# A change to a kernel

A Trainium2 kernel in raw Bass. Each change is traced through the code before it is run; then its result is given, and at the end why.

## The inputs

From the reference program:

~~~python
kernel_name = 'mk_conv_attn_hybrid_d2_conv_nchw256_r2_8e67aa'
~~~

The reference program's inputs, by name, type and shape:

~~~text
x: float32 [2, 128, 32, 32]
L0_conv_gn_weight: float32 [128]
L0_conv_gn_bias: float32 [128]
L0_conv_qkv_weight: float32 [384, 128]
L0_conv_out_weight: float32 [128, 128]
L0_conv_out_bias: float32 [128]
L1_attn_Wk: float32 [128, 128]
L1_attn_bk: float32 [128]
L1_attn_Wq: float32 [128, 128]
L1_attn_bq: float32 [128]
L1_attn_Wv: float32 [128, 128]
L1_attn_bv: float32 [128]
L1_attn_Wr: float32 [128, 128]
L1_attn_br: float32 [128]
L1_ffn_Wr: float32 [128, 8]
L1_ffn_br: float32 [8]
L1_ffn_ln_g: float32 [8, 128]
L1_ffn_ln_b: float32 [8, 128]
L1_ffn_W1: float32 [8, 128, 512]
L1_ffn_b1: float32 [8, 512]
L1_ffn_W2: float32 [8, 512, 128]
L1_ffn_b2: float32 [8, 128]
~~~

## The kernel

This version passes the check below. Parts that the changes do not touch are left out, as marked.

~~~python
import concourse.bass as bass
from concourse import mybir
from contextlib import ExitStack
from math import sqrt
def build_program(nc, x, gn_weight, gn_bias, qkv_weight, out_weight, out_bias, Wk, bk, Wq, bq, Wv, bv, Wr, br,
                  router_w, router_b, ln_g, ln_b, W1, b1, W2, b2, out):
    f32, f32r = mybir.dt.float32, mybir.dt.float32r
    i32, u32 = mybir.dt.int32, mybir.dt.uint32
    ALU, ACT, AX = mybir.AluOpType, mybir.ActivationFunctionType, mybir.AxisListType.X
    B, C, H_, W_ = x.shape
    L = H_ * W_
    P = 128
    J = L // P
    HALF = 512
    HEADS0, HD = 4, 32
    PAIRS = HEADS0 // 2
    UNITS = B * PAIRS
    QT, KT = L // P, L // P
    STEPS = 2 * KT
    SCORE_SCALE = 1.0 / sqrt(C)
    HEADS1, HK = 8, 16
    E, D, HID = W1.shape
# ... lines 23 to 31 stand in the diff
    with ctx:
        base = nc.sbuf_base
        room = [0]
        ctx.enter_context(nc.sbuf_tensor("slab", [P, 208 * 1024 - 512], mybir.dt.uint8))
        start = (base + 31) // 32 * 32
        def at(name, shape, dt, offset):
            size = 4
            for n in shape[1:]:
                size *= n
            return nc.alloc_sbuf_tensor_at(name, list(shape), dt, offset=start + offset), offset + size
        def sb(name, shape, dt=f32):
            t, end = at(name, shape, dt, room[0])
            room[0] = (end + 31) // 32 * 32
            return t
        def sem(name):
            return ctx.enter_context(nc.semaphore(name))
        w1 = sb("w1", [P, E, HID])
        bias1 = sb("bias1", [P, E, HID])
        w2 = sb("w2", [P, E, HC, D])
        bias2 = sb("bias2", [P, E, D])
        wT = sb("wT", [P, 8, P])
        vcol = sb("vcol", [P, 5 + 2 * E])
# ... lines 54 to 56 left out
        ident = sb("ident", [P, P])
        ones = sb("ones", [P, P])
# ... lines 59 to 67 left out
        t2 = sb("t2", [P, B, J, P])
# ... lines 69 to 72 left out
        wrow = attn[:, 0, :].rearrange("p (j c) -> p j c", j=8)
# ... lines 74 to 78 left out
        Qs = sb("Qs", [P, B, HEADS0, L], f32r)
        Ks = sb("Ks", [P, B, HEADS0, L], f32r)
# ... lines 81 to 90 left out
        XR, o = at("XR", [P, 2, P], f32, stack_at)
        XTT, o = at("XTT", [P, 2, P], f32, o)
        H1, o = at("H1", [P, 2, HID], f32, o)
# ... lines 94 to 101 stand in the diff
        gtmp = sb("gtmp", [P, B, 4])
        ve = sb("ve", [P, 2 + 3 * B, J])
# ... lines 104 to 113 stand in the diff
        qst = sb("qst", [P, J, HEADS1, 3])
        lg = sb("lg", [P, J, E])
# ... lines 116 to 119 left out
        wts = sb("wts", [P, B, J, 2])
# ... lines 121 to 126 left out
        tab = sb("tab", [1, B, TILES], i32)
        assert start + room[0] <= nc.sbuf_usable_end
        ps = ctx.enter_context(nc.psum_tensor("ps", [P, 8 * HALF], f32))
        def bank(i, n=1):
            return ps[:, i * HALF:(i + n) * HALF]
        ld_x = [sem(f"ld_x{b}") for b in range(B)]
# ... lines 133 to 142 stand in the diff
        dve_chain, pool_chain, act_chain = sem("dve_chain"), sem("pool_chain"), sem("act_chain")
# ... lines 144 to 150 stand in the diff
        qkv_ready, hi_ready, qk_split, v_sb = sem("qkv_ready"), sem("hi_ready"), sem("qk_split"), sem("v_sb")
        slot_ready, slot_used = sem("slot_ready"), sem("slot_used")
        mhl_ready, mrow_ready = sem("mhl_ready"), sem("mrow_ready")
        st_ready, exp_done, pv_done, o_used = sem("st_ready"), sem("exp_done"), sem("pv_done"), sem("o_used")
        proj_ready, t_sb, F_ready = sem("proj_ready"), sem("t_sb"), sem("F_ready")
        keys_ready, kneg_ready, ek_ready = sem("keys_ready"), sem("kneg_ready"), sem("ek_ready")
        qv_ready, qv_sb = sem("qv_ready"), sem("qv_sb")
        ekT_ready, ekT_sb = sem("ekT_ready"), sem("ekT_sb")
        qsub_ready, qexp_ready, qn_ready = sem("qsub_ready"), sem("qexp_ready"), sem("qn_ready")
        ctx_ready, ct_sb, m1_ready, m1_sb = sem("ctx_ready"), sem("ct_sb"), sem("m1_ready"), sem("m1_sb")
        qT_ready, qT_sb, att_ready, n2_ready = sem("qT_ready"), sem("qT_sb"), sem("att_ready"), sem("n2_ready")
        n2T_ready, n2T_sb, lg_ready = sem("n2T_ready"), sem("n2T_sb"), sem("lg_ready")
        lsub_ready, lexp_ready = sem("lsub_ready"), sem("lexp_ready")
        mask_ready, cum_ready, slots_ready, tab_ready = sem("mask_ready"), sem("cum_ready"), sem("slots_ready"), sem("tab_ready")
        x2_ready = sem("x2_ready")
        xT_ready, xT_sb, h_ready, h_sb = sem("xT_ready"), sem("xT_sb"), sem("h_ready"), sem("h_sb")
        g_ready, gT_ready, gT_sb = sem("g_ready"), sem("gT_ready"), sem("gT_sb")
        y_ready, y_sb = sem("y_ready"), sem("y_sb")
        mix_ready, outT_ready, out_sb = sem("mix_ready"), sem("outT_ready"), sem("out_sb")
        def head(u, hd):
            return 2 * (u % PAIRS) + hd
# ... lines 172 to 183 stand in the diff
                for s in range(LOOP_FROM, LOOP_FROM + 2):
                    step(s, turn)
            for s in range(LOOP_TO, LAST):
                step(s, 0)
        def is_tile(t):
            return 0 <= t < TILES
        block = ctx.enter_context(nc.Block())
# ... lines 191 to 199 stand in the diff
                rows += 1
# ... lines 201 to 210 stand in the diff
                sp.wait_ge(qk_split, 2 * b + 2)
                for hd in range(2):
                    n = head(u, hd)
                    rows = slice(n * HD, (n + 1) * HD)
                    for st, parts in ((Qs, (q_hi, q_hi, q_lo)), (Ks, (k_hi, k_lo, k_hi))):
# ... lines 216 to 238 stand in the diff
                    t = s + 2 * turn
                    if is_tile(s):
                        p = parity(b, s)
# ... lines 242 to 264 stand in the diff
            def link(ins):
                chain[0] += 1
                ins.then_inc(pool_chain, 1)
                pool.wait_ge(pool_chain, chain[0])
# ... lines 269 to 281 left out
            def rsqrt(i):
                n = 1 if i < B else J
                pool.wait_ge(var_ready, i + 1)
                nc.gpsimd.tensor_tensor(rstd[:, i, 0:n], ve[:, i, 0:n], minus_half[:, 0:n], ALU.pow).then_inc(rstd_ready, 1)
# ... lines 286 to 304 left out
            def scatter(b):
                pool.wait_ge(slots_ready, b + 1)
                pool.wait_ge(x2_ready, b + 1)
                for j in range(J):
                    for w in range(2):
                        pool.indirect_dma_start(xs[b][:, :], bass.IndirectOffsetOnAxis(ap=slots[:, b, w, j:j + 1], axis=0),
                                                X2[:, b, j, :], None).then_inc(scattered[b], 16)
# ... lines 312 to 340 stand in the diff
                                 ACT.Copy).then_inc(wT_sb, 1)
            def split(b):
# ... lines 343 to 346 left out
                nc.scalar.activation(q_hi[:, :], bank(4, 2), ACT.Copy, scale=SCORE_SCALE).then_inc(hi_ready, 1)
                act.wait_ge(qkv_ready, 3 * b + 2)
                nc.scalar.activation(k_hi[:, :], bank(6, 2), ACT.Copy).then_inc(hi_ready, 1)
                act.wait_ge(qkv_ready, 3 * b + 3)
                nc.scalar.activation(vT[:, b, :, :].rearrange("p t c -> p (t c)"), bank(2, 2), ACT.Copy).then_inc(v_sb, 1)
            def exps(u, step):
                s = u * STEPS + step
                act.wait_ge(st_ready, s + 1)
                if s >= 3:
                    act.wait_ge(pv_done, s - 2)
                nc.scalar.activation(probs[:, s % 3, :], bank(2 + 2 * (s % 2), 2), ACT.Exp).then_inc(exp_done, 1)
# ... lines 358 to 364 left out
            def a_keyT(b):
                act.wait_ge(ekT_ready, b + 1)
                nc.scalar.activation(xn[:, 1, :], bank(0, 2), ACT.Copy).then_inc(ekT_sb, 1)
            def a_query_exp(b):
# ... lines 369 to 371 left out
            def a_queryT(b):
                act.wait_ge(qT_ready, b + 1)
                nc.scalar.activation(QT_sb[:, :], bank(0, 2), ACT.Copy).then_inc(qT_sb, 1)
            def a_tokenT(b):
                act.wait_ge(n2T_ready, b + 1)
                nc.scalar.activation(QT_sb[:, :], bank(0, 2), ACT.Copy).then_inc(n2T_sb, 1)
# ... lines 378 to 392 stand in the diff
                    if is_tile(s):
                        p = parity(b, s)
                        act.wait_ge(h_sb, n + 1)
                        if TILES * b + s >= 2:
                            act.wait_ge(gT_ready, n - 1)
                        nc.scalar.activation(G[:, p, :], H1[:, p, :], ACT.Gelu).then_inc(g_ready, 1)
                    if is_tile(s - 1):
                        p = parity(b, s - 1)
# ... lines 401 to 417 stand in the diff
            pe.wait_ge(ld_vec, 16 * 7)
            n = 5 + 2 * E
            nc.tensor.transpose(ps[:, 2 * HALF:2 * HALF + n], vrow, ident[0:n, 0:n]).then_inc(vcol_ready, 1)
            pe.wait_ge(ld_wqkv, 16 * HEADS0)
            pe.wait_ge(ld_w, 16 * 5)
# ... lines 423 to 425 left out
            def group_stats(b):
                for i in range(2):
# ... lines 428 to 431 left out
                    src = gmv[:, b, 0:1] if i == 0 else gtmp[:, b, 1:2]
                    nc.tensor.matmul(ps[:, HALF + 2 * b + i:HALF + 2 * b + i + 1], gmat[:, :], src,
                                     start=True, stop=True).then_inc(gn_out, 1)
            def qkv(b):
# ... lines 436 to 446 left out
                    pe.wait_ge(v_sb, b)
                for t in range(KT):
# ... lines 449 to 478 stand in the diff
                    pe.wait_ge(v_sb, B)
                    pe.wait_ge(qk_split, 2 * B)
                    pe.wait_ge(ones_in, 16)
                for hd in range(2):
                    n = head(u, hd)
                    last = nc.tensor.matmul(bank(2 + 2 * (s % 2) + hd), Ks[0:STACK, b, n, kt * P:(kt + 1) * P],
                                            Qs[0:STACK, b, n, qh * HALF:(qh + 1) * HALF], start=True, stop=True)
                last.then_inc(st_ready, 1)
            def values(u, step):
                s = u * STEPS + step
                b, qh, kt = u // PAIRS, step // KT, step % KT
                o = 2 * u + qh
                pe.wait_ge(exp_done, s + 1)
                if kt == 0 and o >= 2:
                    pe.wait_ge(o_used, o - 1)
                for i in range(4):
                    n = head(u, i % 2)
                    w = vT[:, b, kt, n * HD:(n + 1) * HD] if i < 2 else ones[:, 0:HD]
                    last = nc.tensor.matmul(bank(6 + o % 2)[i * HD:(i + 1) * HD, :], w,
                                            probs[:, s % 3, (i % 2) * HALF:(i % 2 + 1) * HALF],
                                            start=kt == 0, stop=kt == KT - 1)
                last.then_inc(pv_done, 1)
            def t_project(b):
                pe.wait_ge(o_used, 4 * b + 4)
                pe.wait_ge(resid_ready, b + 1)
# ... lines 504 to 510 stand in the diff
                    last = nc.tensor.matmul(o, X[:, b, j::J], ident[:, :], start=False, stop=True)
                last.then_inc(proj_ready, 1)
            def t_keys(b):
# ... lines 514 to 518 left out
            def t_query_value(b):
# ... lines 520 to 550 left out
            def t_tokenT(b):
# ... lines 552 to 555 left out
            def t_logits(b):
# ... lines 557 to 561 left out
            def t_counts(b):
                pe.wait_ge(mask_ready, b + 1)
                m = mask[:, :, :].rearrange("p e j -> p (e j)")
# ... lines 565 to 658 stand in the diff
            def link(ins):
                chain[0] += 1
                ins.then_inc(dve_chain, 1)
                dve.wait_ge(dve_chain, chain[0])
            dve.wait_ge(vcol_ready, 1)
            nc.vector.tensor_copy(vcol[:, :], ps[:, 2 * HALF:2 * HALF + 5 + 2 * E]).then_inc(vcol_sb, 1)
# ... lines 665 to 689 left out
            def split(b):
                dve.wait_ge(hi_ready, 2 * b + 1)
                nc.vector.scalar_tensor_tensor(q_lo[:, :], bank(4, 2), SCORE_SCALE, q_hi[:, :].bitcast(f32), ALU.mult,
# ... lines 693 to 702 stand in the diff
                dve.wait_ge(slot_used, g)
                link(nc.vector.tensor_reduce(negm[:, :, :], pm[:, :, :, :], AX, ALU.max, negate=True))
                link(nc.vector.tensor_copy(mhl[:, :, 0, :], negm[:, :, :]))
# ... lines 706 to 716 stand in the diff
                dve.wait_ge(pv_done, u * STEPS + (qh + 1) * KT)
                if o:
                    dve.wait_ge(o_used, o)
                link(nc.vector.reciprocal(rec[:, :], bank(6 + o % 2)[64:128, :]))
                nc.vector.tensor_tensor(attn[64 * pair:64 * pair + 64, b, qh * HALF:(qh + 1) * HALF],
                                        bank(6 + o % 2)[0:64, :], rec[:, :], ALU.mult).then_inc(o_used, 1)
# ... lines 723 to 760 left out
            def v_context(b):
                dve.wait_ge(ctx_ready, b + 1)
                nc.vector.tensor_tensor(CT, ps[:, 0:P], bmask[:, :], ALU.mult).then_inc(ct_sb, 1)
# ... lines 764 to 766 left out
                nc.vector.tensor_scalar_mul(M1, ps[:, HALF:HALF + P], ksum[:, 1:2]).then_inc(m1_sb, 1)
            def v_attend(b):
                dve.wait_ge(att_ready, b + 1)
                t = t2[:, b, :, :].rearrange("p j c -> p (j c)")
                link(nc.vector.scalar_tensor_tensor(t, bank(0, 2), br_c, t, ALU.add, ALU.add))
# ... lines 772 to 778 stand in the diff
                def spread(i):
                    return lst2[:, :, i].unsqueeze(2).broadcast_to([P, J, E])
# ... lines 781 to 797 left out
                for w in range(2):
                    last = nc.vector.tensor_tensor(hot[:, w, :, :], iota_e[:, :].unsqueeze(2).broadcast_to([P, E, J]),
# ... lines 800 to 805 stand in the diff
                                                  seg[:, :, :].rearrange("p e j -> p (e j)"),
                                                  tot.rearrange("p e j -> p (e j)"), 0.0, ALU.mult, ALU.add))
# ... lines 808 to 820 left out
                nc.vector.tensor_copy(slots[:, b, :, :], slotf[:, :, :]).then_inc(slots_ready, 1)
                link(nc.vector.tensor_tensor(cmp, t_iota[:, :, :],
# ... lines 823 to 868 stand in the diff
                    n = TILES * b + s + 2 * turn
# ... lines 870 to 913 stand in the diff
_OUT = ((2, 128, 32, 32), 'float32')
# ... lines 915 to 930 left out
~~~

## The check

Each version is built for the chip and then run in the instruction-level simulator with its race detector on. The run must end, and the outputs must be finite and agree with the reference within bounds. A version can fail by a data race, a semaphore race, a deadlock, NaN or inf, wrong values, a read of memory that it has not written, or a refusal by the build. The simulator fills memory that was never written with NaN and refuses most reads of bytes that still belong to an earlier tile. The race detector takes semaphore waits and drains, with what follows from them, as order. Queue order serves between TensorE's matmuls and transposes, except in the row-tile case below; on another engine it does not order a compute instruction's write after an earlier compute instruction's read, whatever the distance. It also counts as data races, when nothing orders them, two engines on one PSUM bank and 32-partition quadrant, reads included; two matmuls from different row tiles of one tiling mode into one bank and quadrant; and two Pool instructions in which different Q7 cores both read or both write the same 16 partitions, the cores being counted from each operand's start partition. A wait on an engine's compute instruction covers its earlier compute instructions. Most reads of SBUF or PSUM bytes last written under another tensor's name are refused, padding included.

## Change 1, to the kernel above

~~~diff
--- before.py
+++ after.py
@@ -23,9 +23,13 @@
     HC = HID // P
     TILES = (2 * L + E * (P - 1)) // P
     EPS = 1e-5
+    STORE_LAG = 5
+    GROUPS = J // 2
     SPLIT = 3 * HD
     STACK = SPLIT + 2
-    RING = 2 * 2 * QT + 1
+    QH = QT // 2
+    RING = 2 * 2 * QH + 1
+    SLOTS = 2 * UNITS * RING
     xs = [nc.dram_tensor(f"expert_in_{b}", (TILES * P, D), f32).ap() for b in range(B)]
     ys = [nc.dram_tensor(f"expert_out_{b}", (TILES * P, D), f32).ap() for b in range(B)]
     ctx = ExitStack()
@@ -94,8 +98,8 @@
         G, o = at("G", [P, 2, HID], f32, o)
         GT, o = at("GT", [P, 2, HC, P], f32, o)
         Y, o = at("Y", [P, 2, D], f32, o)
-        YG, o = at("YG", [P, 2 * J, D], f32, o)
-        OUT, o = at("OUT", [P, L], f32, o)
+        YG, o = at("YG", [P, B, 2 * J, D], f32, o)
+        OUT, o = at("OUT", [P, B, L], f32, o)
         assert o <= stack_at + 2 * B * HEADS0 * L * 4
         gst = sb("gst", [P, B, 2, 6])
         gmv = sb("gmv", [P, B, 2])
@@ -104,10 +108,10 @@
         rstd = sb("rstd", [P, 2 + 3 * B, J])
         lst = sb("lst", [P, J, 6])
         lmv = sb("lmv", [P, J, 2])
-        pm = sb("pm", [P, 2, QT, 2])
-        negm = sb("negm", [P, 2, QT])
-        mhl = sb("mhl", [P, 2, 2, QT], f32r)
-        mrow = sb("mrow", [4 * QT, P], f32r)
+        pm = sb("pm", [P, 2, QH, 2])
+        negm = sb("negm", [P, 2, QH])
+        mhl = sb("mhl", [P, 2, 2, QH], f32r)
+        mrow = sb("mrow", [4 * QH, P], f32r)
         rec = sb("rec", [64, HALF])
         kneg = sb("kneg", [P, 2])
         ksum = sb("ksum", [P, 2])
@@ -133,10 +137,10 @@
         ld_wqkv, ld_w, ld_vec, ld_rows = sem("ld_wqkv"), sem("ld_w"), sem("ld_vec"), sem("ld_rows")
         ld_w1, ld_b1, ld_w2, ld_b2 = sem("ld_w1"), sem("ld_b1"), sem("ld_w2"), sem("ld_b2")
         stack_in = [sem(f"stack_in{u}") for u in range(UNITS)]
-        mrow_in = [sem(f"mrow_in{u}") for u in range(UNITS)]
+        mrow_in = [sem(f"mrow_in{u}_{h}") for u in range(UNITS) for h in range(2)]
         ones_in, xs_zeroed = sem("ones_in"), sem("xs_zeroed")
         scattered = [sem(f"scattered{b}") for b in range(B)]
-        gathered = [sem(f"gathered{b}") for b in range(B)]
+        gathered = [[sem(f"gathered{b}_{g}") for g in range(J // 2)] for b in range(B)]
         x_in = [sem("x_in_even"), sem("x_in_odd")]
         y_out = [sem("y_out_even"), sem("y_out_odd")]
         stored = sem("stored")
@@ -144,7 +148,7 @@
         ident_ready, consts_ready = sem("ident_ready"), sem("consts_ready")
         wT_ready, wT_sb = sem("wT_ready"), sem("wT_sb")
         vcol_ready, vcol_sb = sem("vcol_ready"), sem("vcol_sb")
-        bias_ready, bias_done, w1_scaled = sem("bias_ready"), sem("bias_done"), sem("w1_scaled")
+        bias_done, bias_added, w1_scaled = sem("bias_done"), sem("bias_added"), sem("w1_scaled")
         gn_in, gn_out = sem("gn_in"), sem("gn_out")
         var_ready, rstd_ready = sem("var_ready"), sem("rstd_ready")
         xn_ready, resid_ready = sem("xn_ready"), sem("resid_ready")
@@ -172,12 +176,25 @@
         LOOP_FROM, TURNS = 4, (TILES - 5) // 2
         LOOP_TO = LOOP_FROM + 2 * TURNS
         LAST = TILES + 2
+        def slots_by(s):
+            return min(SLOTS, RING + -(-(SLOTS - RING) * s // (2 * STEPS)))
+        BIAS_AT = {2 * STEPS + i: (2 * i, 2 * i + 1) for i in range(E // 2)}
+        LAYER1_AT = {2 * STEPS + 4: "project", 42: "keys", 44: "query_value", 47: "keyT", 49: "context",
+                     51: "queryT", 53: "attend", 61: "tokenT", 63: "logits"}
+        LAYER1_AT_TILE = {0: "project", 3: "keys", 5: "query_value", 7: "keyT", 9: "context", 11: "queryT",
+                          12: "attend", 17: "tokenT", 19: "logits", 21: "counts"}
         def parity(b, t):
             return (TILES * b + t) % 2
         def earlier(b, t, p):
             n = TILES * b + t
             return (n + 1 - p) // 2
-        def expert_steps(engine, b, step):
+        def expert_steps(engine, b, step, layer1):
+            if b == 0:
+                for s in range(LAST):
+                    step(s, 0)
+                    for part in layer1.get(LAYER1_AT_TILE.get(s), []):
+                        part(1)
+                return
             for s in range(LOOP_FROM):
                 step(s, 0)
             with engine.Fori(0, TURNS) as turn:
@@ -191,9 +208,6 @@
         @block.sync
         def _(sp):
             sp.dma_start(X[:, 0, :], x[0].rearrange("c h w -> c (h w)")).then_inc(ld_x[0], 16)
-            for n in range(HEADS0):
-                src = qkv_weight[n * SPLIT:(n + 1) * SPLIT, :].rearrange("(s i) c -> i s c", s=3)
-                sp.dma_start(wrow[n * HD:(n + 1) * HD, 0:3, :], src).then_inc(ld_wqkv, 16)
             rows = 0
             for v in (gn_weight, gn_bias, out_bias, bk, br):
                 sp.dma_start(vrow[rows:rows + 1, :], v.rearrange("(a c) -> a c", a=1)).then_inc(ld_vec, 16)
@@ -201,10 +215,10 @@
             for v in (ln_g, ln_b):
                 sp.dma_start(vrow[rows:rows + E, :], v).then_inc(ld_vec, 16)
                 rows += E
-            for n, w in enumerate((out_weight, Wq, Wv, Wk, Wr)):
-                sp.dma_start(wrow[:, 3 + n, :], w).then_inc(ld_w, 16)
             sp.dma_start(X[:, 1, :], x[1].rearrange("c h w -> c (h w)")).then_inc(ld_x[1], 16)
-            sp.dma_start(w1[:, :, :], W1.rearrange("e d h -> d e h")).then_inc(ld_w1, 16)
+            sp.wait_ge(consts_ready, 1)
+            sp.dma_start(Ks[SPLIT:STACK, :, :, :].bitcast(f32).rearrange("s b n (t q) -> s (b n t) q", q=P),
+                         ones[:, :]).then_inc(ones_in, 16)
             def stacks(u):
                 b = u // PAIRS
                 sp.wait_ge(hi_ready, 2 * b + 2)
@@ -216,23 +230,29 @@
                         for r, part in enumerate(parts):
                             sp.dma_start(st[r * HD:(r + 1) * HD, b, n, :].bitcast(f32),
                                          part[rows, :].bitcast(f32)).then_inc(stack_in[u], 16)
-            def max_rows(u):
-                b = u // PAIRS
-                sp.wait_ge(mrow_ready, u + 1)
+            def max_rows(u, qh):
+                b, k = u // PAIRS, 2 * u + qh
+                sp.wait_ge(mrow_ready, k + 1)
                 for hd in range(2):
-                    sp.dma_start(Qs[SPLIT:STACK, b, head(u, hd), :].bitcast(f32).rearrange("s (t q) -> s t q", t=QT),
-                                 mrow[hd * 2 * QT:(hd + 1) * 2 * QT, :].bitcast(f32)).then_inc(mrow_in[u], 16)
-            sp.wait_ge(consts_ready, 1)
-            sp.dma_start(Ks[SPLIT:STACK, :, :, :].bitcast(f32).rearrange("s b n (t q) -> s (b n t) q", q=P),
-                         ones[:, :]).then_inc(ones_in, 16)
+                    dst = Qs[SPLIT:STACK, b, head(u, hd), qh * HALF:(qh + 1) * HALF]
+                    sp.dma_start(dst.bitcast(f32).rearrange("s (t q) -> s t q", t=QH),
+                                 mrow[hd * 2 * QH:(hd + 1) * 2 * QH, :].bitcast(f32)).then_inc(mrow_in[k], 16)
             stacks(0)
             stacks(1)
+            max_rows(0, 0)
             stacks(2)
             stacks(3)
+            sp.dma_start(w1[:, :, :], W1.rearrange("e d h -> d e h")).then_inc(ld_w1, 16)
+            max_rows(0, 1)
+            sp.dma_start(bias1[:, :, :].rearrange("p e h -> p (e h)"),
+                         b1.rearrange("(a e) h -> a (e h)", a=1).broadcast_to([P, E * HID])).then_inc(ld_b1, 16)
+            max_rows(1, 0)
             for e in range(E):
                 sp.dma_start(w2[:, e, :, :], W2[e].rearrange("(c p) d -> p c d", p=P)).then_inc(ld_w2, 16)
-            for u in range(UNITS):
-                max_rows(u)
+            sp.dma_start(bias2[:, :, :].rearrange("p e h -> p (e h)"),
+                         b2.rearrange("(a e) h -> a (e h)", a=1).broadcast_to([P, E * D])).then_inc(ld_b2, 16)
+            for k in range(3, 2 * UNITS):
+                max_rows(k // 2, k % 2)
             def expert_io(b):
                 sp.wait_ge(scattered[b], 16 * 2 * J)
                 def step(s, turn):
@@ -242,23 +262,24 @@
                         if TILES * b + s >= 2:
                             sp.wait_ge(xT_ready, TILES * b - 1 + t)
                         sp.dma_start(XR[:, p, :], xs[b][bass.ts(t, P), :]).then_inc(x_in[p], 16)
-                    if is_tile(s - 3):
-                        p = parity(b, s - 3)
-                        sp.wait_ge(y_sb, TILES * b + t - 2)
-                        sp.dma_start(ys[b][bass.ts(t - 3, P), :], Y[:, p, :]).then_inc(y_out[p], 16)
-                for s in range(3):
+                    if is_tile(s - STORE_LAG):
+                        p = parity(b, s - STORE_LAG)
+                        sp.wait_ge(y_sb, TILES * b + t - STORE_LAG + 1)
+                        sp.dma_start(ys[b][bass.ts(t - STORE_LAG, P), :], Y[:, p, :]).then_inc(y_out[p], 16)
+                turns = (TILES - STORE_LAG) // 2
+                for s in range(STORE_LAG):
                     step(s, 0)
-                with sp.Fori(0, (TILES - 3) // 2) as turn:
-                    for s in (3, 4):
+                with sp.Fori(0, turns) as turn:
+                    for s in range(STORE_LAG, STORE_LAG + 2):
                         step(s, turn)
-                for s in range(3 + 2 * ((TILES - 3) // 2), TILES + 3):
+                for s in range(STORE_LAG + 2 * turns, TILES + STORE_LAG):
                     step(s, 0)
             for b in range(B):
                 expert_io(b)
             for b in range(B):
-                sp.wait_ge(out_sb, b + 1)
-                sp.dma_start(out[b].rearrange("c h w -> c (h w)"), OUT[:, :]).then_inc(stored, 16)
-                sp.wait_ge(stored, 16 * (b + 1))
+                sp.wait_ge(out_sb, GROUPS * (b + 1))
+                sp.dma_start(out[b].rearrange("c h w -> c (h w)"), OUT[:, b, :]).then_inc(stored, 16)
+            sp.wait_ge(stored, 16 * B)
         @block.gpsimd
         def _(pool):
             chain = [0]
@@ -312,29 +333,35 @@
             def gather(b):
                 for p in range(2):
                     pool.wait_ge(y_out[p], 16 * earlier(b, TILES, p))
-                if b:
-                    pool.wait_ge(mix_ready, b)
                 for j in range(J):
                     for w in range(2):
-                        pool.indirect_dma_start(YG[:, 2 * j + w, :], None, ys[b][:, :],
+                        pool.indirect_dma_start(YG[:, b, 2 * j + w, :], None, ys[b][:, :],
                                                 bass.IndirectOffsetOnAxis(ap=slots[:, b, w, j:j + 1], axis=0)
-                                                ).then_inc(gathered[b], 16)
-            for b in range(B):
-                for i in range(3):
-                    rsqrt(B + 3 * b + i)
-                scatter(b)
+                                                ).then_inc(gathered[b][j // 2], 16)
+            pool.wait_ge(bias_done, E)
+            for e in range(E):
+                last = nc.gpsimd.tensor_scalar(w1[:, e, :], w1[:, e, :], vcol[:, 5 + e:6 + e], None, ALU.mult)
+            last.then_inc(w1_scaled, 1)
+            pool.wait_ge(w1_scaled, 1)
+            for i in range(3):
+                rsqrt(B + i)
+            scatter(0)
+            for i in range(3):
+                rsqrt(B + 3 + i)
+            scatter(1)
             for b in range(B):
                 gather(b)
         @block.scalar
         def _(act):
+            for n in range(HEADS0):
+                src = qkv_weight[n * SPLIT:(n + 1) * SPLIT, :].rearrange("(s i) c -> i s c", s=3)
+                act.dma_start(wrow[n * HD:(n + 1) * HD, 0:3, :], src).then_inc(ld_wqkv, 16)
+            for n, w in enumerate((out_weight, Wq, Wv, Wk, Wr)):
+                act.dma_start(wrow[:, 3 + n, :], w).then_inc(ld_w, 16)
             act.dma_start(bqv[:, 0, :], bq.rearrange("(a c) -> a c", a=1).broadcast_to([P, P])).then_inc(ld_rows, 16)
             act.dma_start(bqv[:, 1, :], bv.rearrange("(a c) -> a c", a=1).broadcast_to([P, P])).then_inc(ld_rows, 16)
             act.dma_start(rb[:, :], router_b.rearrange("(a c) -> a c", a=1).broadcast_to([P, E])).then_inc(ld_rows, 16)
             act.dma_start(rw[:, :], router_w).then_inc(ld_rows, 16)
-            act.dma_start(bias1[:, :, :].rearrange("p e h -> p (e h)"),
-                          b1.rearrange("(a e) h -> a (e h)", a=1).broadcast_to([P, E * HID])).then_inc(ld_b1, 16)
-            act.dma_start(bias2[:, :, :].rearrange("p e h -> p (e h)"),
-                          b2.rearrange("(a e) h -> a (e h)", a=1).broadcast_to([P, E * D])).then_inc(ld_b2, 16)
             act.wait_ge(wT_ready, 1)
             nc.scalar.activation(wT[:, 0:4, :], ps[:, 0:4 * P].rearrange("p (j c) -> p j c", j=4), ACT.Copy)
             nc.scalar.activation(wT[:, 4:8, :], ps[:, 4 * P:8 * P].rearrange("p (j c) -> p j c", j=4),
@@ -378,15 +405,15 @@
             def a_route(b):
                 act.wait_ge(lsub_ready, b + 1)
                 nc.scalar.activation(lg[:, :, :], lg[:, :, :], ACT.Exp).then_inc(lexp_ready, 1)
-            layer1 = [a_tokens, a_key_exp, a_keyT, a_query_exp, a_queryT, a_tokenT, a_route]
+            layer1 = {"project": [a_tokens], "keys": [a_key_exp], "keyT": [a_keyT, a_query_exp], "queryT": [a_queryT],
+                      "tokenT": [a_tokenT], "logits": [a_route]}
             split(0)
             split(1)
-            for u in range(UNITS):
-                for step in range(STEPS):
-                    exps(u, step)
-            for b in range(B):
-                for part in layer1:
-                    part(b)
+            for s in range(UNITS * STEPS):
+                exps(s // STEPS, s % STEPS)
+                if s in LAYER1_AT:
+                    for part in layer1.get(LAYER1_AT[s], []):
+                        part(0)
             def experts(b):
                 def step(s, turn):
                     n = TILES * b + s + 2 * turn
@@ -401,17 +428,19 @@
                         act.wait_ge(gT_ready, n)
                         if TILES * b + s >= 3:
                             act.wait_ge(y_ready, n - 2)
-                        nc.scalar.activation(GT[:, p, :, :].rearrange("p c t -> p (c t)"), bank(3 + p),
+                        nc.scalar.activation(GT[:, p, :, :].rearrange("p c t -> p (c t)"), bank(4 + p),
                                              ACT.Copy).then_inc(gT_sb, 1)
-                expert_steps(act, b, step)
+                expert_steps(act, b, step, layer1)
             for b in range(B):
                 experts(b)
             for b in range(B):
-                act.wait_ge(outT_ready, b + 1)
-                if b:
-                    act.wait_ge(stored, 16 * b)
-                v = OUT[:, :].rearrange("c (d j) -> c d j", j=J)
-                nc.scalar.activation(v, ps[:, 0:L].rearrange("c (j d) -> c d j", j=J), ACT.Copy).then_inc(out_sb, 1)
+                v = OUT[:, b, :].rearrange("c (d j) -> c d j", j=J)
+                for g in range(GROUPS):
+                    k = GROUPS * b + g
+                    act.wait_ge(outT_ready, k + 1)
+                    nc.scalar.activation(v[:, :, 2 * g:2 * g + 2],
+                                         bank(k % 2)[:, 0:2 * P].rearrange("c (j d) -> c d j", j=2),
+                                         ACT.Copy).then_inc(out_sb, 1)
         @block.tensor
         def _(pe):
             pe.wait_ge(ident_ready, 1)
@@ -449,30 +478,31 @@
                     last = nc.tensor.matmul(ps[:, 2 * HALF + t * P:2 * HALF + (t + 1) * P],
                                             xn[:, b, t * P:(t + 1) * P], wT[:, 2, :], start=True, stop=True)
                 last.then_inc(qkv_ready, 1)
-            def max_slot(u, i):
-                g = u * RING + i
+            def max_slot(g):
+                k, i = g // RING, g % RING
+                u, qh = k // 2, k % 2
                 b = u // PAIRS
-                if i == 0:
+                if i == 0 and qh == 0:
                     pe.wait_ge(stack_in[u], 16 * 12)
                 if g >= 2:
                     pe.wait_ge(slot_used, g - 1)
                 elif g == 1:
                     pe.wait_ge(var_ready, B)
                 if i < RING - 1:
-                    hd, t, h = i // (2 * QT), (i // 2) % QT, i % 2
+                    hd, t, h = i // (2 * QH), QH * qh + (i // 2) % QH, i % 2
                     n = head(u, hd)
                     last = nc.tensor.matmul(bank(g % 2), Qs[0:SPLIT, b, n, t * P:(t + 1) * P],
                                             Ks[0:SPLIT, b, n, h * HALF:(h + 1) * HALF], start=True, stop=True)
                 else:
-                    pe.wait_ge(mhl_ready, u + 1)
-                    last = nc.tensor.transpose(ps[0:4 * QT, (g % 2) * HALF:(g % 2) * HALF + P],
+                    pe.wait_ge(mhl_ready, k + 1)
+                    last = nc.tensor.transpose(ps[0:4 * QH, (g % 2) * HALF:(g % 2) * HALF + P],
                                                mhl[:, :, :, :].bitcast(f32).rearrange("p h s t -> p (h s t)"), ident[:, :])
                 last.then_inc(slot_ready, 1)
             def scores(u, step):
                 s = u * STEPS + step
                 b, qh, kt = u // PAIRS, step // KT, step % KT
-                if step == 0:
-                    pe.wait_ge(mrow_in[u], 16 * 2)
+                if kt == 0:
+                    pe.wait_ge(mrow_in[2 * u + qh], 16 * 2)
                 if s >= 2:
                     pe.wait_ge(exp_done, s - 1)
                 else:
@@ -504,7 +534,7 @@
                 if b:
                     pe.wait_ge(slots_ready, b)
                 else:
-                    pe.wait_ge(slot_used, UNITS * RING)
+                    pe.wait_ge(bias_added, E)
                 for j in range(J):
                     o = ps[:, j * P:(j + 1) * P]
                     nc.tensor.matmul(o, attn[:, b, j::J], wT[:, 3, :], start=True, stop=False)
@@ -565,94 +595,97 @@
                 nc.tensor.matmul(ps[:, HALF:HALF + E * J], upper[:, :], m, start=True, stop=True)
                 nc.tensor.matmul(ps[:, HALF + E * J:HALF + 2 * E * J], ones[:, :], m, start=True,
                                  stop=True).then_inc(cum_ready, 1)
-            layer1 = [t_project, t_keys, t_query_value, t_keyT, t_context, t_queryT, t_attend, t_tokenT, t_logits, t_counts]
-            def expert_bias():
-                pe.wait_ge(ld_w1, 16)
-                for e in range(E):
-                    pe.wait_ge(bias_ready, e + 1)
-                    nc.tensor.matmul(bank(e % 2 + 6), H1[:, e % 2, 0:P], w1[:, e, :], start=True,
-                                     stop=True).then_inc(bias_done, 1)
+            layer1 = {"project": [t_project], "keys": [t_keys], "query_value": [t_query_value], "keyT": [t_keyT],
+                      "context": [t_context], "queryT": [t_queryT], "attend": [t_attend], "tokenT": [t_tokenT],
+                      "logits": [t_logits], "counts": [t_counts]}
+            def expert_bias(e):
+                if e == 0:
+                    pe.wait_ge(ld_w1, 16)
+                    pe.wait_ge(slot_used, SLOTS)
+                if e >= 2:
+                    pe.wait_ge(bias_added, e - 1)
+                nc.tensor.matmul(bank(e % 2), vcol[:, 5 + E + e:6 + E + e].broadcast_to([P, P]), w1[:, e, :], start=True,
+                                 stop=True).then_inc(bias_done, 1)
             group_stats(0)
             qkv(0)
             group_stats(1)
             qkv(1)
-            for i in range(RING):
-                max_slot(0, i)
-            for u in range(UNITS):
-                scores(u, 0)
-                for step in range(STEPS):
-                    if step + 1 < STEPS:
-                        scores(u, step + 1)
-                    if u + 1 < UNITS:
-                        for i in range(2 * step, 2 * step + 2):
-                            max_slot(u + 1, i)
-                    values(u, step)
-                if u + 1 < UNITS:
-                    max_slot(u + 1, RING - 1)
-            for b in range(B):
-                pe.wait_ge(consts_ready, 2)
-                if b == 0:
-                    pe.wait_ge(ld_rows, 16 * 4)
-                for part in layer1:
-                    part(b)
-            pe.wait_ge(o_used, 2 * UNITS)
-            expert_bias()
+            for g in range(slots_by(0)):
+                max_slot(g)
+            scores(0, 0)
+            for s in range(UNITS * STEPS):
+                if s + 1 < UNITS * STEPS:
+                    scores((s + 1) // STEPS, (s + 1) % STEPS)
+                for g in range(slots_by(s), slots_by(s + 1)):
+                    max_slot(g)
+                for e in BIAS_AT.get(s, ()):
+                    expert_bias(e)
+                if s in LAYER1_AT:
+                    if s == min(LAYER1_AT):
+                        pe.wait_ge(consts_ready, 2)
+                        pe.wait_ge(ld_rows, 16 * 4)
+                    for part in layer1[LAYER1_AT[s]]:
+                        part(0)
+                values(s // STEPS, s % STEPS)
+            t_counts(0)
             def experts(b):
                 def x_transpose(s, turn):
                     p = parity(b, s)
                     n = TILES * b + s + 2 * turn
                     pe.wait_ge(x_in[p], 16 * (earlier(b, s, p) + 1 + turn))
                     if b == 0 and s == 0:
-                        pe.wait_ge(slots_ready, B)
-                    if TILES * b + s >= 2:
-                        pe.wait_ge(xT_sb, n - 1)
-                    nc.tensor.transpose(ps[:, p * P:(p + 1) * P], XR[:, p, :], ident[:, :]).then_inc(xT_ready, 1)
+                        pe.wait_ge(o_used, 2 * UNITS)
+                    if TILES * b + s >= 4:
+                        pe.wait_ge(y_sb, n - 3)
+                    nc.tensor.transpose(bank(6 + p)[:, P:2 * P], XR[:, p, :], ident[:, :]).then_inc(xT_ready, 1)
+                expert_of = {}
+                def load_expert(s, turn):
+                    if s not in expert_of or not isinstance(turn, int):
+                        expert_of[s] = pe.value_load(tab[0:1, b, bass.ds(s + 2 * turn, 1)], min_val=0, max_val=E - 1)
+                    return expert_of[s]
                 def step(s, turn):
                     n = TILES * b + s + 2 * turn
                     if s == 0:
                         x_transpose(0, 0)
                     if is_tile(s):
                         p = parity(b, s)
-                        e = pe.value_load(tab[0:1, b, bass.ds(s + 2 * turn, 1)], min_val=0, max_val=E - 1)
+                        e = load_expert(s, turn)
                         pe.wait_ge(xT_sb, n + 1)
-                        if TILES * b + s >= 2:
-                            pe.wait_ge(h_sb, n - 1)
-                        nc.tensor.matmul(bank(1 + p), XTT[:, p, :], w1[:, e, :], start=True, stop=True).then_inc(h_ready, 1)
+                        nc.tensor.matmul(bank(2 + p), XTT[:, p, :], w1[:, e, :], start=True, stop=True).then_inc(h_ready, 1)
                     if is_tile(s - 1):
                         p = parity(b, s - 1)
                         pe.wait_ge(g_ready, n)
-                        if TILES * b + s >= 3:
-                            pe.wait_ge(gT_sb, n - 2)
                         for c in range(HC):
-                            last = nc.tensor.transpose(ps[:, (3 + p) * HALF + c * P:(3 + p) * HALF + (c + 1) * P],
-                                                       G[:, p, c * P:(c + 1) * P], ident[:, :])
+                            last = nc.tensor.transpose(bank(4 + p)[:, c * P:(c + 1) * P], G[:, p, c * P:(c + 1) * P],
+                                                       ident[:, :])
                         last.then_inc(gT_ready, 1)
                     if is_tile(s + 1):
                         x_transpose(s + 1, turn)
                     if is_tile(s - 2):
                         p = parity(b, s - 2)
-                        e = pe.value_load(tab[0:1, b, bass.ds(s - 2 + 2 * turn, 1)], min_val=0, max_val=E - 1)
+                        e = load_expert(s - 2, turn)
                         pe.wait_ge(gT_sb, n - 1)
-                        if TILES * b + s >= 4:
-                            pe.wait_ge(y_sb, n - 3)
                         for c in range(HC):
-                            last = nc.tensor.matmul(ps[:, (5 + p) * HALF:(5 + p) * HALF + D], GT[:, p, c, :],
-                                                    w2[:, e, c, :], start=c == 0, stop=c == HC - 1)
+                            last = nc.tensor.matmul(bank(6 + p)[:, 0:D], GT[:, p, c, :], w2[:, e, c, :], start=c == 0,
+                                                    stop=c == HC - 1)
                         last.then_inc(y_ready, 1)
                 if b == 0:
                     pe.wait_ge(w1_scaled, 1)
                     pe.wait_ge(ld_w2, 16 * E)
                 pe.wait_ge(tab_ready, b + 1)
-                expert_steps(pe, b, step)
+                expert_steps(pe, b, step, layer1)
             for b in range(B):
                 experts(b)
+            pe.wait_ge(slots_ready, B)
             for b in range(B):
-                pe.wait_ge(mix_ready, b + 1)
-                if b:
-                    pe.wait_ge(out_sb, b)
-                for j in range(J):
-                    last = nc.tensor.transpose(ps[:, j * P:(j + 1) * P], t2[:, b, j, :], ident[:, :])
-                last.then_inc(outT_ready, 1)
+                for g in range(GROUPS):
+                    k = GROUPS * b + g
+                    pe.wait_ge(mix_ready, k + 1)
+                    if k >= 2:
+                        pe.wait_ge(out_sb, k - 1)
+                    for j in range(2):
+                        last = nc.tensor.transpose(bank(k % 2)[:, j * P:(j + 1) * P], t2[:, b, 2 * g + j, :], ident[:, :])
+                    last.then_inc(outT_ready, 1)
         @block.vector
         def _(dve):
             chain = [0]
@@ -693,10 +726,10 @@
                                                ALU.subtract).then_inc(qk_split, 1)
                 dve.wait_ge(hi_ready, 2 * b + 2)
                 nc.vector.tensor_tensor(k_lo[:, :], bank(6, 2), k_hi[:, :].bitcast(f32), ALU.subtract).then_inc(qk_split, 1)
-            def max_slot(u, i):
-                g = u * RING + i
+            def max_slot(g):
+                k, i = g // RING, g % RING
                 if i < RING - 1:
-                    hd, t, h = i // (2 * QT), (i // 2) % QT, i % 2
+                    hd, t, h = i // (2 * QH), (i // 2) % QH, i % 2
                     dve.wait_ge(slot_ready, g + 1)
                     nc.vector.tensor_reduce(pm[:, hd, t, h:h + 1], bank(g % 2), AX, ALU.max).then_inc(slot_used, 1)
                     return
@@ -706,11 +739,11 @@
                 nc.vector.tensor_tensor(mhl[:, :, 1, :], negm[:, :, :], mhl[:, :, 0, :].bitcast(f32),
                                         ALU.subtract).then_inc(mhl_ready, 1)
                 dve.wait_ge(slot_ready, g + 1)
-                if u:
-                    dve.wait_ge(mrow_in[u - 1], 16 * 2)
-                nc.vector.tensor_copy(mrow[:, :], ps[0:4 * QT, (g % 2) * HALF:(g % 2) * HALF + P]).then_inc(mrow_ready, 1)
-                dve.wait_ge(mrow_ready, u + 1)
-                nc.vector.nop().then_inc(slot_used, 1)
+                if k:
+                    dve.wait_ge(mrow_in[k - 1], 16 * 2)
+                nc.vector.tensor_copy(mrow[:, :], ps[0:4 * QH, (g % 2) * HALF:(g % 2) * HALF + P]).then_inc(mrow_ready, 1)
+                dve.wait_ge(mrow_ready, k + 1)
+                dve.sem_inc(slot_used, 1)
             def normalise(u, qh):
                 o = 2 * u + qh
                 b, pair = u // PAIRS, u % PAIRS
@@ -772,7 +805,7 @@
                 layer_norm(t2[:, b, :, :], F, B + 3 * b + 1, n2_ready)
                 dve.wait_ge(n2_ready, b + 1)
                 layer_norm(F, X2[:, b, :, :], B + 3 * b + 2, x2_ready)
-            def v_route(b):
+            def v_gates(b):
                 dve.wait_ge(lg_ready, b + 1)
                 link(nc.vector.tensor_tensor(lg[:, :, :], ps[:, 0:J * E].rearrange("p (j e) -> p j e", j=J),
                                              rb[:, :].unsqueeze(1).broadcast_to([P, J, E]), ALU.add))
@@ -800,6 +833,7 @@
                                                    topf[:, :, w].unsqueeze(1).broadcast_to([P, E, J]), ALU.is_equal)
                 link(last)
                 nc.vector.tensor_tensor(mask[:, :, :], hot[:, 0, :, :], hot[:, 1, :, :], ALU.add).then_inc(mask_ready, 1)
+            def v_slots(b):
                 dve.wait_ge(cum_ready, b + 1)
                 link(nc.vector.tensor_copy(tot.rearrange("p e j -> p (e j)"), ps[:, HALF + E * J:HALF + 2 * E * J]))
                 link(nc.vector.tensor_tensor_scan(incl.rearrange("p e j -> p (e j)"),
@@ -823,46 +857,35 @@
                                              cnt[0:1, 1, :].unsqueeze(1).broadcast_to([1, TILES, E]), ALU.is_ge))
                 link(nc.vector.tensor_reduce(tabf[:, :], cmp, AX, ALU.add))
                 nc.vector.tensor_scalar_min(tab[0:1, b, :], tabf[:, :], float(E - 1)).then_inc(tab_ready, 1)
-            layer1 = [v_tokens, v_key_max, v_query_value, v_query_softmax, v_context, v_attend, v_route]
-            def expert_weights():
-                dve.wait_ge(o_used, 2 * UNITS)
-                dve.wait_ge(ld_b1, 16)
-                for e in range(E):
-                    if e >= 2:
-                        dve.wait_ge(bias_done, e - 1)
-                    col = vcol[:, 5 + E + e:6 + E + e]
-                    nc.vector.tensor_scalar(H1[:, e % 2, 0:P], ones[:, :], col, None, ALU.mult).then_inc(bias_ready, 1)
-                    if e >= 1:
-                        dve.wait_ge(bias_done, e)
-                        nc.vector.tensor_tensor(bias1[:, e - 1, :], bias1[:, e - 1, :], bank((e - 1) % 2 + 6), ALU.add)
-                dve.wait_ge(bias_done, E)
-                nc.vector.tensor_tensor(bias1[:, E - 1, :], bias1[:, E - 1, :], bank((E - 1) % 2 + 6), ALU.add)
-                for e in range(E):
-                    last = nc.vector.tensor_scalar_mul(w1[:, e, :], w1[:, e, :], vcol[:, 5 + e:6 + e])
-                last.then_inc(w1_scaled, 1)
-                dve.wait_ge(w1_scaled, 1)
+            layer1 = {"project": [v_tokens], "keys": [v_key_max], "query_value": [v_query_value],
+                      "keyT": [v_query_softmax], "context": [v_context], "attend": [v_attend], "logits": [v_gates],
+                      "counts": [v_slots]}
+            def expert_bias(e):
+                if e == 0:
+                    dve.wait_ge(ld_b1, 16)
+                dve.wait_ge(bias_done, e + 1)
+                nc.vector.tensor_tensor(bias1[:, e, :], bias1[:, e, :], bank(e % 2), ALU.add).then_inc(bias_added, 1)
             group_norm(0)
             split(0)
             group_norm(1)
             split(1)
-            dve.wait_ge(consts_ready, 2)
-            for i in range(RING):
-                max_slot(0, i)
-            for u in range(UNITS):
-                for step in range(STEPS):
-                    if u + 1 < UNITS:
-                        for i in range(2 * step, 2 * step + 2):
-                            max_slot(u + 1, i)
-                    if step == KT + 1:
-                        normalise(u, 0)
-                if u + 1 < UNITS:
-                    max_slot(u + 1, RING - 1)
-                normalise(u, 1)
-            dve.wait_ge(ld_rows, 16 * 4)
-            for b in range(B):
-                for part in layer1:
-                    part(b)
-            expert_weights()
+            for g in range(slots_by(0)):
+                max_slot(g)
+            for s in range(UNITS * STEPS):
+                for g in range(slots_by(s), slots_by(s + 1)):
+                    max_slot(g)
+                if s % KT == 1 and s > KT:
+                    normalise((s // KT - 1) // 2, (s // KT - 1) % 2)
+                for e in BIAS_AT.get(s, ()):
+                    expert_bias(e)
+                if s in LAYER1_AT:
+                    if s == min(LAYER1_AT):
+                        dve.wait_ge(ld_rows, 16 * 4)
+                        dve.wait_ge(consts_ready, 2)
+                    for part in layer1.get(LAYER1_AT[s], []):
+                        part(0)
+            normalise(UNITS - 1, 1)
+            v_slots(0)
             def experts(b):
                 def x_copy(s, turn):
                     p = parity(b, s)
@@ -870,44 +893,50 @@
                     dve.wait_ge(xT_ready, n + 1)
                     if TILES * b + s >= 2:
                         dve.wait_ge(h_ready, n - 1)
-                    nc.vector.tensor_copy(XTT[:, p, :], ps[:, p * P:(p + 1) * P]).then_inc(xT_sb, 1)
+                    nc.vector.tensor_copy(XTT[:, p, :], bank(6 + p)[:, P:2 * P]).then_inc(xT_sb, 1)
+                expert_of = {}
+                def load_expert(s, turn):
+                    if s not in expert_of or not isinstance(turn, int):
+                        expert_of[s] = dve.value_load(tab[0:1, b, bass.ds(s + 2 * turn, 1)], min_val=0, max_val=E - 1)
+                    return expert_of[s]
                 def step(s, turn):
                     n = TILES * b + s + 2 * turn
                     if s == 0:
                         x_copy(0, 0)
                     if is_tile(s):
                         p = parity(b, s)
-                        e = dve.value_load(tab[0:1, b, bass.ds(s + 2 * turn, 1)], min_val=0, max_val=E - 1)
+                        e = load_expert(s, turn)
                         dve.wait_ge(h_ready, n + 1)
                         if TILES * b + s >= 2:
                             dve.wait_ge(g_ready, n - 1)
-                        nc.vector.tensor_tensor(H1[:, p, :], bank(1 + p), bias1[:, e, :], ALU.add).then_inc(h_sb, 1)
+                        nc.vector.tensor_tensor(H1[:, p, :], bank(2 + p), bias1[:, e, :], ALU.add).then_inc(h_sb, 1)
                     if is_tile(s + 1):
                         x_copy(s + 1, turn)
                     if is_tile(s - 2):
                         p = parity(b, s - 2)
-                        e = dve.value_load(tab[0:1, b, bass.ds(s - 2 + 2 * turn, 1)], min_val=0, max_val=E - 1)
+                        e = load_expert(s - 2, turn)
                         dve.wait_ge(y_ready, n - 1)
                         before = earlier(b, s - 2, p)
                         if before:
                             dve.wait_ge(y_out[p], 16 * (before + turn))
-                        nc.vector.tensor_tensor(Y[:, p, :], ps[:, (5 + p) * HALF:(5 + p) * HALF + D], bias2[:, e, :],
+                        nc.vector.tensor_tensor(Y[:, p, :], bank(6 + p)[:, 0:D], bias2[:, e, :],
                                                 ALU.add).then_inc(y_sb, 1)
                 dve.wait_ge(tab_ready, b + 1)
-                expert_steps(dve, b, step)
+                expert_steps(dve, b, step, layer1)
             dve.wait_ge(ld_b2, 16)
             for b in range(B):
                 experts(b)
             for b in range(B):
-                dve.wait_ge(gathered[b], 16 * 2 * J)
-                for w in range(2):
-                    for j in range(J):
-                        t = t2[:, b, j, :]
-                        last = nc.vector.scalar_tensor_tensor(t, YG[:, 2 * j + w, :], wts[:, b, j, w:w + 1], t, ALU.mult,
-                                                              ALU.add)
-                    if w == 0:
-                        link(last)
-                last.then_inc(mix_ready, 1)
+                for g in range(GROUPS):
+                    dve.wait_ge(gathered[b][g], 16 * 4)
+                    for w in range(2):
+                        for j in (2 * g, 2 * g + 1):
+                            t = t2[:, b, j, :]
+                            last = nc.vector.scalar_tensor_tensor(t, YG[:, b, 2 * j + w, :], wts[:, b, j, w:w + 1], t,
+                                                                  ALU.mult, ALU.add)
+                        if w == 0:
+                            link(last)
+                    last.then_inc(mix_ready, 1)
 _INS = ['x', 'L0_conv_gn_weight', 'L0_conv_gn_bias', 'L0_conv_qkv_weight', 'L0_conv_out_weight', 'L0_conv_out_bias',
         'L1_attn_Wk', 'L1_attn_bk', 'L1_attn_Wq', 'L1_attn_bq', 'L1_attn_Wv', 'L1_attn_bv', 'L1_attn_Wr', 'L1_attn_br',
         'L1_ffn_Wr', 'L1_ffn_br', 'L1_ffn_ln_g', 'L1_ffn_ln_b', 'L1_ffn_W1', 'L1_ffn_b1', 'L1_ffn_W2', 'L1_ffn_b2']
~~~

### Trace

1. Hunks in order.
- Constants: `QH`, `RING = 2 * 2 * QH + 1`, `SLOTS`, `GROUPS`, `STORE_LAG = 5`.
- `YG` and `OUT` gain a B dimension; `pm`, `negm`, `mhl`, `mrow` halve.
- `mrow_in` per half unit, `gathered` per group, `bias_ready` replaced by `bias_added`.
- New tables `slots_by`, `BIAS_AT`, `LAYER1_AT`, `LAYER1_AT_TILE`; `expert_steps` unrolls b = 0 with layer 1 of batch 1 inside.
- SP: weight loads reordered, `max_rows` per half, store lag 5, final stores.
- Pool: w1 scaling; gathers per group.
- ACT: weight DMAs, layer 1 inside the exps, output by groups.
- PE: half rings, bias matmul from `vcol`, layer 1 on banks 0 and 1, expert banks 2 to 7, several waits dropped.
- DVE: `v_route` split, `bias_added`, cached registers, grouped mix.

2. Sizes. L = 1024, J = QT = KT = 8, STEPS = 16, UNITS = 4, so QH = 4, RING = 17, SLOTS = 136. `BIAS_AT` runs 32..32+E/2-1 and "project" sits at 36, which fits E = 8; TILES = (2048+1016)//128 = 23 and LAST = 25, so "counts" at 21 is reached. With HID = 512 the overlay takes 1024+1024+3*4096+1024+16384+8192 = 39936 bytes of 65536. Space closes.

3. Half rings: is each ring complete before its scores? PE issues scores(8k) in iteration 8k-1, after `slots_by(8k-1)` slots. k=1: 17+ceil(119*7/32) = 44, against 34 needed; k=2: 17+56 = 73 against 51; `slots_by(32)` = 136. The last slots of the last ring are issued in iteration 31. `mrow` holds 16 rows, ordered h, s, t; head hd takes rows 8hd..8hd+7, and the destination is 2 x 4 x 128. Shapes agree. Reuse of `mrow` is closed by `dve.wait_ge(mrow_in[k - 1], 16 * 2)`, that of `mhl` by the wait on `slot_ready`, that of `pm` by the link on `negm`.

4. `dve.sem_inc(slot_used, 1)` replaces a nop. Could it fire before the copy out of PSUM ends? `dve.wait_ge(mrow_ready, k + 1)` stands directly before it, so completion is known. The SP order has no cycle: `max_rows(0, 0)` needs ring 0, which needs `stack_in[0]` and finished group norms; `stacks(2)` is wanted only at slot 68.

5. Bias. The stationary operand is `vcol[:, 5+E+e:6+E+e].broadcast_to([P, P])`, a step-0 free dimension in SBUF, fp32 as is w1; the partition dimension still steps one row. The result is the beta-weighted column sum of w1, repeated on all rows. Banks 0 and 1 are free by `pe.wait_ge(slot_used, SLOTS)`, and e>=2 waits `bias_added, e - 1`. The vcol copy precedes on DVE, hence is covered by that wait. Batch 0's project waits `bias_added, E`.

6. w1 scaling on Pool: does PE still read w1? `pool.wait_ge(bias_done, E)` covers all E matmuls, and through PE the DMA and vcol. All instructions are SBUF-only over 128 partitions, each Q7 core working on its own 16. PE waits `w1_scaled` before the experts. The three layer-norm rsqrts of batch 0 follow this wait; bias ends at s=35 before project at 36, so there is no cycle.

7. Layer 1 of batch 0 within attention. t_project needs `o_used` 4; DVE normalises o at s = 8(o+1)+1, so o=3 falls at 33. In iteration s PE issues scores(s+1) first, then the part, then values(s); ACT does exps(s), then its part. ACT at 42 needs DVE's keys, which need PE's at 42; exps(42) needs scores issued at 41. At 63 logits precedes values(63), and nothing in the chain logits, gates, route needs values(63). normalise(3,1) comes after the loop, then `v_slots(0)`, with `t_counts(0)` on PE. Visible banks for layer 1 are 0 and 1 (`bank(0, 2)`, `ps[:, 0:P]`, `ps[:, HALF:HALF + P]`). The bodies of query_value, keyT, context and attend on PE are left out; the bank of each cannot be confirmed.

8. Overlay: can XR overwrite Qs while scores read it? SP waits `scattered[0]`, which follows `slots_ready`, which follows normalise(3,1) and its `pv_done` 64. All scores are behind. H1 is not written during attention.

9. Banks 6 and 7 now hold both the X transpose (columns 128..255) and Y (0..127). The Trainium skill's PSUM page makes any PE/DVE overlap in one bank and quadrant a collision, so columns do not help. Step s on PE: h(s), gT(s-1), xT(s+1), y(s-2).
- xT(n) against DVE reading Y(n-4): `pe.wait_ge(y_sb, n - 3)` covers tile n-4. Y(n-2) is issued after xT(n).
- y(s-2) against x_copy(s): h(s) waited `xT_sb, n + 1`.
- xT(n) against x_copy(n-2): h(n-2) waited for it.

10. The batch boundary deserves its own look. xT of tile 23 waits only `y_sb` 20, yet Y(21), in the same bank 7, has already been issued, and DVE may be reading it. Also `tab_ready` 2 comes at tile 21, too early to help. But `pe.wait_ge(x_in[p], ...)` for tile 23 needs SP's load, issued after `expert_io(0)` has ended; its last step s=27 waits `y_sb` 0+27-5+1 = 23. All Y reads are over, so this is ordered.

11. Dropped waits. h(s) into bank 2+p against DVE's read of tile s-2: gT(s-2) in step s-1 waited `g_ready` s-1, and Gelu waited `h_sb`. gT(s-1) against ACT's read of tile s-3: y(s-3) in step s-1 waited `gT_sb` s-2. Both are covered. For tile 23 they are covered by the finished drain.

12. Store lag. Y(t) waits the store of t-2, which SP issues at step t+3 after loading XR(t+3), which needs `xT_ready` t+2, made in PE step t. Y(t) is DVE step t+2, so no cycle. SP turns = 9, loop to 22, tail 23..27.

13. Cached experts. In the loop `turn` is no int, so entries 2, 3, 4, 5 are reloaded each trip. Tail 22..24 loads 22, 20, 21 and reuses 22. In b = 0 the dictionary keeps 23 values; whether registers then run short is not shown.

14. Batch 1's layer 1 follows the same step order on every engine; project waits `slots_ready` 1 for banks 0 and 1. Pool runs scatter(0) before rsqrt(B+3), and scatter(0) needs nothing from batch 1.

15. Output. Each `gathered[b][g]` gets 4 DMAs, matching 16*4. The mix links w=0 before w=1. Transposes wait `slots_ready, B`, `mix_ready` k+1 and `out_sb` k-1 for the bank's last user. OUT has its own half per batch, and `stored` is awaited at 32.

16. Weighing. No printed line fails. The riskiest new access is xT(23) into bank 7, closed by SP's wait on `y_sb` 23 ahead of `x_in`. What remains uncertain is the unprinted layer-1 bodies (a bank beyond 1, or a scratch buffer shared with attention, would race) and register supply. The forecast is that the version passes.

Verdict before the run: it passes the check (chance of passing: 74 in 100).

### Result

The version failed with a data race.

~~~text
PsumBankConflict: PSUM bank conflict (core 0): PE WRITE(ps) and the earlier DVE READ(ps) both use PSUM bank 6, partitions 0-31, and nothing orders them: the earlier instruction is DVE instruction #548 and engine PE is only synchronized with DVE instructions through #547.
Prior Instruction I-5275 : DVE TensorTensor out=[dt.float32@Y_88_set:[[256, 128], [1, 128]]] in=[dt.float32@ps_set+3072:[[4096, 128], [1, 128]], dt.float32@bias2_52_set:R[DVE_tmp_5280][[1024, 128], [1, 128]]] op=AluOpType.add  update:S[y_sb]++1
Current Instruction I-3285 :  PE Matmult out=[dt.float32@ps_set+3072:[[4096, 128], [1, 128]]] in=[dt.float32@w2_51_set:R[PE_tmp_3283][[4096, 128], [1, 128]], dt.float32@GT_87_set:[[1024, 128], [1, 128]]] start_tensor_calc=True stop_tensor_calc=False tile_size=(128, 128) tile_position=(0, 0) 
~~~

## Trying a fix

The message names the start=True matmul of a Y tile in bank 6 and DVE's earlier Y read (#548); PE knows DVE only through #547. The change dropped `pe.wait_ge(y_sb, n - 3)` before the Y matmul, leaving it only in `x_transpose`. With TILES = 23, no transpose runs at s = 22, 23 or 24 of batch 0. The last one, xT(22) at s = 21, waited for `y_sb` 19. At s = 23, `g_ready` 23 brings order through DVE's h(22), which covers Y(19). At s = 24, Y(22) enters bank 6, but DVE reads Y(20) just after h(22). Batch 1's s = 24 repeats this in bank 7. The repair must order Y(s-4)'s read before Y(s-2). The wait directly at the matmul serves both batches and every loop turn.

~~~diff
--- before.py
+++ after.py
@@ -666,4 +666,6 @@
                         e = load_expert(s - 2, turn)
                         pe.wait_ge(gT_sb, n - 1)
+                        if TILES * b + s >= 4:
+                            pe.wait_ge(y_sb, n - 3)
                         for c in range(HC):
                             last = nc.tensor.matmul(bank(6 + p)[:, 0:D], GT[:, p, c, :], w2[:, e, c, :], start=c == 0,
~~~

At s = 24 the count is 21 for batch 0 and 44 for batch 1, which covers Y(20) and Y(43), so both tails are ordered. DVE's read of tile s-4 needs nothing from PE's Y(s-2), and its store needs only earlier transposes, so no cycle arises. The waited increments come in DVE order. Batch 1's layer 1 comes before the reported point in PE order; batch 1's experts and the grouped output may still hide a second fault. Chance of passing: 85 in 100.

The patched version passed the check.

The run confirms that the returned `y_sb` wait closes the race in the simulator; the patched version was not run on a chip. It cures the fault and gives up no overlap beyond the missing order: elsewhere that order already held. Two wordings are loose to the point of error. "leaving it only in `x_transpose`": the change itself put the `y_sb` wait there. "no transpose runs at s = 22, 23": G's transposes do; only X transposes are absent.

## Why change 1 failed

The deciding rule comes from the check's text and the PSUM page of the Trainium skill: TensorE and VectorE may not overlap in one bank and quadrant. A Y matmul therefore needs order after DVE's read of the Y two tiles earlier.

Before the change, `pe.wait_ge(y_sb, n - 3)` stood directly before each Y matmul from the fifth step of batch 0 on, the draining steps of both batches included. On a chip an overlap raises `PSUM_COLLISION` and the read mostly returns wrong data. Whether the timing on a chip would bring the two accesses together was not tested.

The trace in hindsight. Step 9 went wrong. It listed hazards between the X transpose and Y in banks 6 and 7, but never the Y matmul against DVE's read of the Y two tiles earlier in the same bank. Its line "Y(n-2) is issued after xT(n)" assumed that an X transpose always precedes; for tiles 21 and 22 there is no xT(23) or xT(24) in batch 0.

Step 11, "Dropped waits", looked at h and gT and skipped the deleted `y_sb` wait. Walking steps 22 to 24 by hand would have shown it: `if is_tile(s + 1)` fails from step 22 on, `if is_tile(s - 1)` fails at 24, and `if is_tile(s - 2)` still writes. Step 16's "No printed line fails" is false for the same reason.

Step 10's order for the next batch's first tile, through SP's wait on `y_sb` 23, holds, but it comes after the failing matmul. The patched version needed nothing there.

To carry over. When a pipelined loop loses an explicit wait because another stage's wait implies it, run the draining steps, where that other stage no longer issues, and check each remaining access against the earlier conflicting accesses on other engines; in PSUM that means any access to the same bank and quadrant.
